# Two-layer gated cross-attention decoder with bit-plane FFN and routed experts

A Trainium2 kernel in Tile, and a series of changes to it. Each change is traced through the code, then its result is given.

The kernel keeps all four batches of `x` in `x_sb` and updates them in place, mostly through `add_to_x`. Layer 0 runs attention per batch and an FFN whose weights `w0` are built from bit planes, while `route` sorts batch 0's tokens into 128-row expert blocks. Layer 1 then runs 64 attention steps over batch, head group and head as a software pipeline, with the expert blocks for batch 0 slotted between steps by `moe_work`. TensorE does the matmuls into eight PSUM banks (`psA` 3, `psS` 2, `psT` 2, `psO` 1), ScalarE and VectorE evacuate them and compute the softmax, and GpSimd does the powers and indirect DMAs. Tile derives every semaphore from the order of accesses in the code and gives each tile a slot of its tag at its first write.

## The inputs

The reference program's inputs, by name, type and shape:

~~~text
x: float32 [4, 512, 512]
ctx_1024: float32 [4, 512, 256]
g_xattn: float32 [2]
g_ffn: float32 [2]
L0_xattn_Wq: float32 [128, 256]
L0_xattn_bq: float32 [128]
L0_xattn_Wk: float32 [128, 256]
L0_xattn_bk: float32 [128]
L0_ffn_pweight: float32 [512, 512, 4]
L0_ffn_nweight: float32 [512, 512, 4]
L0_ffn_exps: float32 [4]
L0_ffn_bexps: float32 [4]
L0_ffn_mask_weight: float32 [4]
L0_ffn_scale: float32 [1]
L0_ffn_pbias: float32 [512, 4]
L0_ffn_nbias: float32 [512, 4]
L0_ffn_biasscale: float32 [1]
L1_xattn_Wq: float32 [512, 2048]
L1_xattn_Wk: float32 [256, 2048]
L1_xattn_Wv: float32 [256, 2048]
L1_xattn_Wo: float32 [2048, 512]
L1_xattn_gq: float32 [128]
L1_xattn_gk: float32 [128]
L1_ffn_topk_idx: int32 [2, 256, 4]
L1_ffn_topk_weight: float32 [2, 256, 4]
L1_ffn_gate_weight: float32 [16, 352, 512]
L1_ffn_up_weight: float32 [16, 352, 512]
L1_ffn_down_weight: float32 [16, 512, 352]
~~~

## The kernel

This version passes the check below.

~~~python
from contextlib import ExitStack
import concourse.bass as bass
import concourse.tile as tile
from concourse import mybir
from concourse.masks import make_identity
from concourse._compat import with_exitstack
F32 = mybir.dt.float32
I32 = mybir.dt.int32
AF = mybir.ActivationFunctionType
ALU = mybir.AluOpType
AX = mybir.AxisListType
P = 128
NB = 4
S = 512
DM = 512
CD = 256
D = 128
H = 16
G = 2
NG = H // G
NE = 16
FF = 352
TOPK = 4
NBITS = 4
NC = S // P
KC = DM // P
CC = CD // P
FCH = [(0, 128), (128, 128), (256, 96)]
NSLOT = 2 * NE - 1
SPILL = 1
TB = 32
EPS = 1e-5
STEP = float(2**NBITS - 1)
MAGIC = 12582912.0
SMALL = {}
_at = 0
for _name, _n in (
    ("g_xattn", 2), ("g_ffn", 2), ("exps", NBITS), ("bexps", NBITS), ("mask", NBITS),
    ("scale", 1), ("biasscale", 1), ("bq", 1), ("bk", 1), ("gq", 1), ("gk", 1),
    ("pbias", KC * NBITS), ("nbias", KC * NBITS), ("topw", NC * TOPK),
):
    SMALL[_name] = (_at, _at + _n)
    _at += _n
NSMALL = _at
@with_exitstack
def tile_gated_decoder(
    ctx: ExitStack,
    tc: tile.TileContext,
    x_d: bass.AP,
    ctxT_d: bass.AP,
    small_d: bass.AP,
    topi_d: bass.AP,
    wq0_d: bass.AP,
    wk0_d: bass.AP,
    pw_d: bass.AP,
    nw_d: bass.AP,
    wq1_d: bass.AP,
    wk1_d: bass.AP,
    wv1_d: bass.AP,
    wo1_d: bass.AP,
    gate_d: bass.AP,
    up_d: bass.AP,
    down_d: bass.AP,
    out_d: bass.AP,
):
    nc = tc.nc
    const = ctx.enter_context(tc.tile_pool(name="const", bufs=1))
    work = ctx.enter_context(tc.tile_pool(name="work", bufs=2))
    tiny = ctx.enter_context(tc.tile_pool(name="tiny", bufs=8))
    psum = ctx.enter_context(tc.tile_pool(name="psum", bufs=2, space=bass.MemoryType.PSUM))
    dram = ctx.enter_context(tc.tile_pool(name="dram", bufs=1, space=bass.MemoryType.DRAM))
    layer0 = ExitStack()
    pool0 = layer0.enter_context(tc.tile_pool(name="layer0", bufs=2))
    def ps(tag, bufs):
        return psum.tile([P, 512], F32, tag=tag, bufs=bufs, name=tag)
    def ps_a():
        return ps("psA", 3)
    def ps_s():
        return ps("psS", 2)
    def ps_t():
        return ps("psT", 2)
    def ps_o():
        return ps("psO", 1)
    def big():
        return work.tile([P, 4, 512], F32, tag="big", bufs=2, name="big")
    def kvt():
        return work.tile([P, 4, 512], F32, tag="kv", bufs=2, name="kv")
    def lnt():
        return work.tile([P, KC, S], F32, tag="lnT", bufs=2, name="lnT")
    def row(tag, bufs):
        return work.tile([P, 512], F32, tag=tag, bufs=bufs, name=tag)
    def col(n, tag):
        return tiny.tile([P, n], F32, tag=tag, name=tag)
    small = const.tile([P, NSMALL], F32, name="small")
    nc.sync.dma_start(small, small_d)
    wq0 = const.tile([P, CC, D], F32, name="wq0")
    nc.sync.dma_start(wq0, wq0_d.rearrange("(c p) d -> p c d", p=P))
    wk0 = const.tile([P, CC, D], F32, name="wk0")
    nc.sync.dma_start(wk0, wk0_d.rearrange("(c p) d -> p c d", p=P))
    ctxT = const.tile([P, CC, NB * S], F32, name="ctxT")
    x_sb = const.tile([P, NB * NC, DM], F32, name="x_sb")
    ctxT_v = ctxT_d.rearrange("(c p) t -> p c t", p=P)
    x_v = x_d.rearrange("(t p) d -> p t d", p=P)
    out_v = out_d.rearrange("(t p) d -> p t d", p=P)
    for b in range(NB):
        nc.sync.dma_start(ctxT[:, :, b * S : (b + 1) * S], ctxT_v[:, :, b * S : (b + 1) * S])
        nc.sync.dma_start(x_sb[:, b * NC : (b + 1) * NC, :], x_v[:, b * NC : (b + 1) * NC, :])
    topi = const.tile([P, NC * TOPK], I32, name="topi")
    nc.sync.dma_start(topi, topi_d)
    ident = const.tile([P, P], F32, name="ident")
    make_identity(nc, ident)
    ones = const.tile([P, P], F32, name="ones")
    nc.gpsimd.memset(ones, 1.0)
    mhalf = const.tile([P, 16], F32, name="mhalf")
    nc.gpsimd.memset(mhalf, -0.5)
    def sm(name):
        lo, hi = SMALL[name]
        return small[:, lo:hi]
    tg = const.tile([P, 4], F32, name="tg")
    nc.scalar.activation(tg, small[:, 0:4], AF.Tanh)
    gqk = const.tile([P, 1], F32, name="gqk")
    nc.vector.tensor_scalar(gqk, sm("gq"), sm("gk"), float(D) ** -0.5, ALU.mult, ALU.mult)
    def rsqrt(out, v, n):
        nc.gpsimd.tensor_tensor(out, v, mhalf[:, :n], ALU.pow)
    def layernorm_rows(b):
        mv = tiny.tile([P, NC, 2], F32, tag="mv", name="mv")
        for c in range(NC):
            st = col(6, "st")
            nc.vector.bn_stats(st, x_sb[:, b * NC + c, :])
            nc.vector.bn_aggr(mv[:, c, :], st)
        ve = col(NC, "ve")
        nc.vector.tensor_scalar(ve, mv[:, :, 1], EPS, None, ALU.add)
        rs = col(NC, "rs")
        rsqrt(rs, ve, NC)
        return mv, rs
    def normalised(b, c, mv, rs):
        xn = row("xn", 2)
        nc.vector.tensor_scalar(
            xn, x_sb[:, b * NC + c, :], mv[:, c, 0:1], rs[:, c : c + 1], ALU.subtract, ALU.mult
        )
        return xn
    def layernorm_T(b):
        t = lnt()
        mv, rs = layernorm_rows(b)
        for c in range(NC):
            xn = normalised(b, c, mv, rs)
            pt = ps_t()
            for k in range(KC):
                nc.tensor.transpose(pt[:, k * P : (k + 1) * P], xn[:, k * P : (k + 1) * P], ident)
            nc.scalar.copy(
                t[:, :, c * P : (c + 1) * P], pt.rearrange("p (k q) -> p k q", k=KC)
            )
        return t
    def softmax(sc, scale=None):
        nmax = col(1, "nmax")
        nc.vector.tensor_reduce(nmax, sc, AX.X, ALU.max, negate=True)
        if scale is not None:
            sb = col(1, "sb")
            nc.vector.tensor_tensor(sb, nmax, scale, ALU.mult)
            nmax = sb
        e = row("prob", 4)
        den = col(1, "den")
        nc.scalar.activation(
            e, sc, AF.Exp, bias=nmax, scale=1.0 if scale is None else scale, accum_out=den
        )
        rden = col(1, "rden")
        nc.vector.reciprocal(rden, den)
        nc.vector.tensor_scalar(e, e, rden, None, ALU.mult)
        return e
    def transpose_probs(e, dst, c):
        pt = ps_t()
        for k in range(4):
            nc.tensor.transpose(pt[:, k * P : (k + 1) * P], e[:, k * P : (k + 1) * P], ident)
        src = pt.rearrange("p (k q) -> p k q", k=4)
        if c % 2:
            nc.scalar.copy(dst[:, :, c * P : (c + 1) * P], src)
        else:
            nc.vector.tensor_copy(dst[:, :, c * P : (c + 1) * P], src)
    def turn_probs(e, tP, c):
        nc.vector.transpose(
            tP[:, :, c, :], e.rearrange("p (j r) -> p j r", r=TB)
        )
    def move_probs(tP):
        pT = big()
        for t in range(P // TB):
            for g in range(P // TB):
                nc.sync.dma_start(
                    pT[t * TB : (t + 1) * TB, :, g * P : (g + 1) * P],
                    tP[g * TB : (g + 1) * TB, t :: P // TB].rearrange("r j c q -> r j (c q)"),
                )
        return pT
    def add_to_x(t, src, gate):
        nc.vector.scalar_tensor_tensor(x_sb[:, t, :], src, gate, x_sb[:, t, :], ALU.mult, ALU.add)
    def l0_scores(b):
        qk = []
        for w, bias in ((wq0, sm("bq")), (wk0, sm("bk"))):
            pp = ps_a()
            for c in range(CC):
                nc.tensor.matmul(
                    pp, w[:, c, :], ctxT[:, c, b * S : (b + 1) * S], start=(c == 0), stop=(c == CC - 1)
                )
            t = row("qT", 3)
            nc.vector.tensor_scalar(t, pp, bias, None, ALU.add)
            qk.append(t)
        es = []
        for c in range(NC):
            sc = ps_s()
            nc.tensor.matmul(sc, qk[0][:, c * P : (c + 1) * P], qk[1], start=True, stop=True)
            es.append(softmax(sc))
        return es
    def l0_apply(b, es):
        lx = layernorm_T(b)
        at = big()
        for c in range(NC):
            transpose_probs(es[c], at, c)
        for c in range(NC):
            pp = ps_a()
            for k in range(KC):
                nc.tensor.matmul(
                    pp, lx[:, k, c * P : (c + 1) * P], at[:, k, :], start=(k == 0), stop=(k == KC - 1)
                )
            add_to_x(b * NC + c, pp, tg[:, 0:1])
    em = const.tile([P, NBITS], F32, name="em")
    nc.scalar.activation(em, sm("mask"), AF.Tanh, scale=0.5)
    nc.vector.tensor_scalar(em, em, 1.0, 0.25, ALU.add, ALU.mult)
    nc.vector.tensor_tensor(em, em, sm("exps"), ALU.mult)
    nc.vector.tensor_scalar(em, em, sm("scale"), None, ALU.mult)
    w0 = kvt()
    pw_v = pw_d.rearrange("(c p) n o -> c p n o", p=P)
    nw_v = nw_d.rearrange("(c p) n o -> c p n o", p=P)
    HB = NBITS // 2
    def load_bits(i):
        c, n = divmod(i, 2)
        pw = pool0.tile([P, HB, DM], F32, tag="pw", name="pw")
        nw = pool0.tile([P, HB, DM], F32, tag="nw", name="nw")
        nc.sync.dma_start(pw, pw_v[c, :, n * HB : (n + 1) * HB, :])
        nc.sync.dma_start(nw, nw_v[c, :, n * HB : (n + 1) * HB, :])
        return pw, nw
    def weigh_bits(i, pw, nw):
        c, n = divmod(i, 2)
        nc.scalar.activation(pw, pw, AF.Tanh, scale=0.5)
        nc.scalar.activation(nw, nw, AF.Tanh, scale=0.5)
        nc.gpsimd.tensor_tensor(pw, pw, nw, ALU.subtract)
        for j in range(HB):
            bit = n * HB + j
            e = em[:, bit : bit + 1]
            if bit == 0:
                nc.vector.tensor_scalar(w0[:, c, :], pw[:, j, :], e, None, ALU.mult)
            else:
                nc.vector.scalar_tensor_tensor(
                    w0[:, c, :], pw[:, j, :], e, w0[:, c, :], ALU.mult, ALU.add
                )
    bits = {i: load_bits(i) for i in range(2)}
    es = l0_scores(0)
    for b in range(NB):
        nxt = l0_scores(b + 1) if b + 1 < NB else None
        l0_apply(b, es)
        es = nxt
        for i in (2 * b, 2 * b + 1):
            weigh_bits(i, *bits[i])
            if i + 2 < 2 * KC:
                bits[i + 2] = load_bits(i + 2)
    def bcast(ap, shape):
        return ap.to_broadcast(shape)
    tw = const.tile([P, NC * TOPK], F32, name="tw")
    nc.vector.tensor_scalar(tw, sm("topw"), tg[:, 3:4], 0.5, ALU.mult, ALU.mult)
    posi = const.tile([P, TOPK, NC], I32, name="posi")
    rowi = const.tile([P, NSLOT], I32, name="rowi")
    wrow = const.tile([P, KC + len(FCH), NE], I32, name="wrow")
    over = const.tile([P, 1], I32, name="over")
    list_d = dram.tile([NSLOT * P, 1], I32, name="list_d")
    xn_d = dram.tile([S, DM], F32, name="xn_d")
    y_d = dram.tile([NSLOT * P, DM], F32, name="y_d")
    def route():
        def small_tile(shape, tag, dtype=F32):
            return pool0.tile(shape, dtype, tag=tag, bufs=1, name=tag)
        CE = [P, NC, NE]
        lower = small_tile([P, P], "lower")
        nc.gpsimd.affine_select(
            lower, ones, [[1, P]], ALU.is_gt, 0.0, base=0, channel_multiplier=-1
        )
        ei = small_tile([P, NE], "ei", I32)
        nc.gpsimd.iota(ei, [[1, NE]], base=0, channel_multiplier=0)
        ef = small_tile([P, NE], "ef")
        nc.vector.tensor_copy(ef, ei)
        toki = small_tile([P, NC], "toki", I32)
        nc.gpsimd.iota(toki, [[P, NC]], base=0, channel_multiplier=1)
        parti = small_tile([P, 1], "parti", I32)
        nc.gpsimd.iota(parti, [[0, 1]], base=0, channel_multiplier=1)
        partf = small_tile([P, 1], "partf")
        nc.vector.tensor_copy(partf, parti)
        none = small_tile([P, NSLOT], "none", I32)
        nc.gpsimd.memset(none, 0)
        nc.gpsimd.dma_start(list_d.rearrange("(b p) o -> p (b o)", p=P), none)
        idx = small_tile([P, NC * TOPK], "idx")
        nc.vector.tensor_copy(idx, topi)
        idx_v = idx.rearrange("p (c k) -> p c k", k=TOPK)
        ef_b = ef.unsqueeze(1).broadcast_to(CE)
        hit = small_tile([P, TOPK, NC, NE], "hit")
        for k in range(TOPK):
            nc.vector.tensor_tensor(
                hit[:, k], ef_b, idx_v[:, :, k].unsqueeze(2).broadcast_to(CE), ALU.is_equal
            )
        m = small_tile(CE, "m")
        nc.vector.tensor_tensor(m, hit[:, 0], hit[:, 1], ALU.max)
        nc.vector.tensor_tensor(m, m, hit[:, 2], ALU.max)
        nc.vector.tensor_tensor(m, m, hit[:, 3], ALU.max)
        mf = m.rearrange("p c e -> p (c e)")
        pr = ps_o()
        nc.tensor.matmul(pr[:, 0 : NC * NE], lower, mf, start=True, stop=True)
        nc.tensor.matmul(pr[:, NC * NE : 2 * NC * NE], ones, mf, start=True, stop=True)
        both = small_tile([P, 2, NC, NE], "both")
        nc.vector.tensor_copy(both.rearrange("p a c e -> p (a c e)"), pr[:, 0 : 2 * NC * NE])
        rank, n = both[:, 0], small_tile([P, NE], "n")
        nc.vector.tensor_copy(n, both[:, 1, 0])
        for c in range(1, NC):
            nc.vector.tensor_tensor(rank[:, c], rank[:, c], n, ALU.add)
            nc.vector.tensor_tensor(n, n, both[:, 1, c], ALU.add)
        extra = small_tile([P, NE], "extra")
        nc.vector.tensor_scalar(extra, n, P + 0.5, None, ALU.is_ge)
        for j in (2, 3):
            nc.vector.scalar_tensor_tensor(extra, n, j * P + 0.5, extra, ALU.is_ge, ALU.add)
        upto = extra
        for sh in (1, 2, 4, 8):
            nxt = small_tile([P, NE], f"upto{sh}")
            nc.vector.tensor_copy(nxt[:, 0:sh], upto[:, 0:sh])
            nc.vector.tensor_tensor(nxt[:, sh:], upto[:, sh:], upto[:, : NE - sh], ALU.add)
            upto = nxt
        nc.vector.tensor_copy(over, upto[:, NE - 1 : NE])
        blk = small_tile(CE, "blk")
        nc.vector.tensor_scalar(blk, rank, P - 0.5, None, ALU.is_ge)
        for j in (2, 3):
            nc.vector.scalar_tensor_tensor(blk, rank, j * P - 0.5, blk, ALU.is_ge, ALU.add)
        off = small_tile([P, NE], "off")
        nc.vector.tensor_tensor(off, upto, extra, ALU.subtract)
        nc.vector.tensor_tensor(off, off, ef, ALU.subtract)
        nc.vector.tensor_scalar(off, off, float(NE - 1), None, ALU.add)
        jump = small_tile(CE, "jump")
        nc.vector.tensor_tensor(jump, blk, off.unsqueeze(1).broadcast_to(CE), ALU.add)
        isover = small_tile(CE, "isover")
        nc.vector.tensor_scalar(isover, blk, 0.5, None, ALU.is_ge)
        nc.vector.tensor_tensor(jump, jump, isover, ALU.mult)
        nc.vector.tensor_tensor(jump, jump, blk, ALU.subtract)
        nc.vector.tensor_tensor(jump, jump, ef_b, ALU.add)
        pos = small_tile(CE, "pos")
        nc.vector.scalar_tensor_tensor(
            pos.rearrange("p c e -> p (c e)"), jump.rearrange("p c e -> p (c e)"), float(P),
            rank.rearrange("p c e -> p (c e)"), ALU.mult, ALU.add,
        )
        posf = small_tile([P, TOPK, NC], "posf")
        for k in range(TOPK):
            nc.vector.tensor_tensor(hit[:, k], hit[:, k], pos, ALU.mult)
            nc.vector.tensor_reduce(posf[:, k], hit[:, k], AX.X, ALU.add)
        nc.vector.tensor_copy(posi, posf)
        KE = [P, NE, NE]
        cmp = small_tile(KE, "cmp")
        nc.vector.tensor_tensor(
            cmp, upto.unsqueeze(1).broadcast_to(KE), ef.unsqueeze(2).broadcast_to(KE), ALU.is_le
        )
        oe = small_tile([P, NE], "oe")
        nc.vector.tensor_reduce(oe, cmp, AX.X, ALU.add)
        nc.vector.tensor_scalar(oe, oe, float(NE - 1), None, ALU.min)
        oer = small_tile([P, KC + len(FCH), NE], "oer")
        for k in range(KC + len(FCH)):
            size, at = (DM, k * P) if k < KC else (FF, (k - KC) * P)
            nc.vector.tensor_scalar(oer[:, k], oe, float(size), partf, ALU.mult, ALU.add)
            nc.vector.tensor_scalar(oer[:, k], oer[:, k], float(at), None, ALU.add)
        nc.vector.tensor_copy(wrow, oer)
        for k in range(TOPK):
            for c in range(NC):
                nc.gpsimd.indirect_dma_start(
                    out=list_d[:, :],
                    out_offset=bass.IndirectOffsetOnAxis(ap=posi[:, k, c : c + 1], axis=0),
                    in_=toki[:, c : c + 1],
                    in_offset=None,
                )
        nc.gpsimd.dma_start(rowi, list_d.rearrange("(b p) o -> p (b o)", p=P))
    route()
    db = const.tile([P, KC, NBITS], F32, name="db")
    dbf = db.rearrange("p c n -> p (c n)")
    nc.vector.tensor_tensor(dbf, sm("pbias"), sm("nbias"), ALU.subtract)
    bcol = const.tile([P, KC], F32, name="bcol")
    lo = SMALL["bexps"][0]
    nc.vector.tensor_scalar(bcol, db[:, :, 0], small[:, lo : lo + 1], None, ALU.mult)
    for n in range(1, NBITS):
        nc.vector.scalar_tensor_tensor(
            bcol, db[:, :, n], small[:, lo + n : lo + n + 1], bcol, ALU.mult, ALU.add
        )
    nc.vector.tensor_scalar(bcol, bcol, -1.0, 1.0, ALU.max, ALU.min)
    nc.vector.tensor_scalar(bcol, bcol, STEP, None, ALU.mult)
    nc.vector.tensor_scalar(bcol, bcol, MAGIC, None, ALU.add)
    nc.vector.tensor_scalar(bcol, bcol, MAGIC, None, ALU.subtract)
    nc.vector.tensor_scalar(bcol, bcol, 1.0 / STEP, sm("biasscale"), ALU.mult, ALU.mult)
    nc.vector.tensor_scalar(bcol, bcol, tg[:, 2:3], None, ALU.mult)
    pb = ps_o()
    for c in range(KC):
        bb = tiny.tile([P, P], F32, tag="bb", bufs=2, name="bb")
        nc.vector.tensor_scalar(bb, ones, bcol[:, c : c + 1], None, ALU.mult)
        nc.tensor.matmul(pb[:, c * P : (c + 1) * P], bb, ident, start=True, stop=True)
    brow = row("y", 1)
    nc.vector.tensor_copy(brow, pb)
    for b in range(NB):
        lx = layernorm_T(b)
        for c in range(NC):
            t = b * NC + c
            nc.gpsimd.tensor_tensor(x_sb[:, t, :], x_sb[:, t, :], brow, ALU.add)
            pp = ps_a()
            for k in range(KC):
                nc.tensor.matmul(
                    pp, lx[:, k, c * P : (c + 1) * P], w0[:, k, :], start=(k == 0), stop=(k == KC - 1)
                )
            add_to_x(t, pp, tg[:, 2:3])
    layer0.close()
    moe = ctx.enter_context(tc.tile_pool(name="moe", bufs=1))
    lx1 = {0: layernorm_T(0)}
    wq_v = wq1_d.rearrange("(c p) n -> p c n", p=P)
    wk_v = wk1_d.rearrange("(c p) n -> p c n", p=P)
    wv_v = wv1_d.rearrange("(c p) n -> p c n", p=P)
    wo_v = wo1_d.rearrange("(h p) n -> p h n", p=P)
    GD = G * D
    weights = {}
    outs = {}
    pair = {}
    steps = [(b, g, h) for b in range(NB) for g in range(NG) for h in range(G)]
    def load_group(b, g):
        wq = work.tile([P, KC, GD], F32, tag="wq", name="wq")
        wkv = work.tile([P, CC, 2, GD], F32, tag="wkv", name="wkv")
        cols = slice(g * GD, (g + 1) * GD)
        nc.sync.dma_start(wkv[:, :, 0, :], wk_v[:, :, cols])
        nc.sync.dma_start(wkv[:, :, 1, :], wv_v[:, :, cols])
        nc.sync.dma_start(wq, wq_v[:, :, cols])
        weights[b, g] = (wq, wkv)
    def load_out(b, g):
        wo = work.tile([P, G, DM], F32, tag="wo", name="wo")
        nc.sync.dma_start(wo, wo_v[:, g * G : (g + 1) * G, :])
        outs[b, g] = wo
    def keys_values(b, g):
        wkv = weights[b, g][1]
        kv = kvt()
        for c in range(NC):
            pp = ps_a()
            for k in range(CC):
                nc.tensor.matmul(
                    pp,
                    ctxT[:, k, b * S + c * P : b * S + (c + 1) * P],
                    wkv[:, k, :, :].rearrange("p a n -> p (a n)"),
                    start=(k == 0),
                    stop=(k == CC - 1),
                )
            nc.scalar.copy(kv[:, c, :], pp)
        kpart = kv[:, :, 0:GD]
        ksq = work.tile([P, NC, GD], F32, tag="ksq", bufs=1, name="ksq")
        nc.scalar.activation(ksq, kpart, AF.Square)
        kss = col(NC * G, "kss")
        nc.vector.tensor_reduce(
            kss, ksq.rearrange("p c (h d) -> p (c h) d", h=G), AX.X, ALU.add
        )
        nc.vector.tensor_scalar(kss, kss, 1.0 / D, EPS, ALU.mult, ALU.add)
        rk = col(NC * G, "rk")
        rsqrt(rk, kss, NC * G)
        for c in range(NC):
            for h in range(G):
                seg = kv[:, c, h * D : (h + 1) * D]
                nc.vector.tensor_scalar(seg, seg, rk[:, c * G + h : c * G + h + 1], None, ALU.mult)
        oT = work.tile([P, G, S], F32, tag="oT", name="oT")
        pair[b, g] = [None, kv, oT]
    def keys_T(b, g):
        kv = pair[b, g][1]
        kT = work.tile([P, G, S], F32, tag="kT", name="kT")
        for h in range(G):
            pt = ps_t()
            for c in range(NC):
                nc.tensor.transpose(
                    pt[:, c * P : (c + 1) * P], kv[:, c, h * D : (h + 1) * D], ident
                )
            nc.vector.tensor_scalar(kT[:, h, :], pt, gqk, None, ALU.mult)
        pair[b, g][0] = kT
    def queries(b, g, h):
        wq = weights[b, g][0]
        pp = ps_a()
        for k in range(KC):
            nc.tensor.matmul(
                pp, wq[:, k, h * D : (h + 1) * D], lx1[b][:, k, :], start=(k == 0), stop=(k == KC - 1)
            )
        sq = row("sq", 2)
        nc.scalar.activation(sq, pp, AF.Square)
        qT = row("qT", 3)
        nc.scalar.copy(qT, pp)
        return qT, sq
    def query_scales(sq):
        pq = ps_o()
        for c in range(NC):
            nc.tensor.matmul(
                pq[:, c : c + 1], sq[:, c * P : (c + 1) * P], ones[:, 0:1], start=True, stop=True
            )
        v = col(NC, "qss")
        nc.vector.tensor_scalar(v, pq[:, 0:NC], 1.0 / D, EPS, ALU.mult, ALU.add)
        rq = col(NC, "rq")
        rsqrt(rq, v, NC)
        return rq
    def values(i, pT):
        b, g, h = steps[i]
        _, kv, oT = pair[b, g]
        po = ps_o()
        for k in range(NC):
            nc.tensor.matmul(
                po, kv[:, k, GD + h * D : GD + (h + 1) * D], pT[:, k, :], start=(k == 0), stop=(k == NC - 1)
            )
        nc.scalar.copy(
            oT[:, h, :].rearrange("p (c g r) -> p c g r", c=NC, r=TB),
            po.rearrange("p (g c r) -> p c g r", c=NC, r=TB),
        )
    def project(b, g):
        oT, wo = pair[b, g][2], outs[b, g]
        for c in range(NC):
            pp = ps_a()
            for j in range(G):
                nc.tensor.matmul(
                    pp, oT[:, j, c * P : (c + 1) * P], wo[:, j, :], start=(j == 0), stop=(j == G - 1)
                )
            add_to_x(b * NC + c, pp, tg[:, 1:2])
        if g == NG - 1 and b > 0:
            nc.sync.dma_start(
                out_v[:, b * NC : (b + 1) * NC, :], x_sb[:, b * NC : (b + 1) * NC, :]
            )
    gate_v = gate_d.rearrange("e i n -> (e i) n")
    up_v = up_d.rearrange("e i n -> (e i) n")
    down_v = down_d.rearrange("e i n -> (e i) n")
    def clear_rows():
        zero = row("y", 1)
        nc.vector.memset(zero, 0.0)
        for s in range(NE + SPILL, NSLOT):
            nc.sync.dma_start(y_d[s * P : (s + 1) * P, :], zero)
    def moe_rows():
        mv, rs = layernorm_rows(0)
        for c in range(NC):
            nc.sync.dma_start(xn_d[c * P : (c + 1) * P, :], normalised(0, c, mv, rs))
    def load_block(s):
        gu = moe.tile([P, 2, KC, FF], F32, tag="gu", name="gu")
        dn = moe.tile([P, len(FCH), DM], F32, tag="dn", name="dn")
        if s < NE:
            nc.sync.dma_start(gu[:, 0], gate_d[s].rearrange("(c p) n -> p c n", p=P))
            nc.sync.dma_start(gu[:, 1], up_d[s].rearrange("(c p) n -> p c n", p=P))
            nc.sync.dma_start(dn[:, 0:2, :], down_d[s, 0:256, :].rearrange("(c p) n -> p c n", p=P))
            nc.sync.dma_start(dn[:96, 2, :], down_d[s, 256:352, :])
        else:
            j = s - NE
            def gather(out, table, k, n):
                nc.gpsimd.indirect_dma_start(
                    out=out,
                    out_offset=None,
                    in_=table,
                    in_offset=bass.IndirectOffsetOnAxis(ap=wrow[:n, k, j : j + 1], axis=0),
                )
            for k in range(KC):
                gather(gu[:, 0, k, :], gate_v, k, P)
                gather(gu[:, 1, k, :], up_v, k, P)
            for f, (_, n) in enumerate(FCH):
                gather(dn[:n, f, :], down_v, KC + f, n)
        xg = row("xg", 1)
        nc.gpsimd.indirect_dma_start(
            out=xg,
            out_offset=None,
            in_=xn_d[:, :],
            in_offset=bass.IndirectOffsetOnAxis(ap=rowi[:, s : s + 1], axis=0),
        )
        return gu, dn, xg
    def hidden(gu, xg):
        pt = ps_t()
        for k in range(KC):
            nc.tensor.transpose(pt[:, k * P : (k + 1) * P], xg[:, k * P : (k + 1) * P], ident)
        xgT = row("xgT", 1)
        nc.scalar.copy(xgT, pt)
        pg, pu = ps_a(), ps_a()
        for a, pp in ((0, pg), (1, pu)):
            for k in range(KC):
                nc.tensor.matmul(
                    pp[:, :FF], xgT[:, k * P : (k + 1) * P], gu[:, a, k, :],
                    start=(k == 0), stop=(k == KC - 1),
                )
        hh = moe.tile([P, FF], F32, tag="hh", name="hh")
        nc.scalar.activation(hh, pg[:, :FF], AF.Tanh, scale=0.5)
        nc.vector.scalar_tensor_tensor(hh, hh, 1.0, pg[:, :FF], ALU.add, ALU.mult)
        nc.vector.tensor_tensor(hh, hh, pu[:, :FF], ALU.mult)
        return hh
    def down(s, hh, dn):
        pt = ps_t()
        for f, (lo, n) in enumerate(FCH):
            nc.tensor.transpose(pt[:n, f * P : (f + 1) * P], hh[:, lo : lo + n], ident)
        hT = moe.tile([P, len(FCH) * P], F32, tag="hT", name="hT")
        nc.scalar.copy(hT[:, 0 : 2 * P], pt[:, 0 : 2 * P])
        nc.scalar.copy(hT[:96, 2 * P :], pt[:96, 2 * P : 3 * P])
        py = ps_a()
        for f, (_, n) in enumerate(FCH):
            nc.tensor.matmul(
                py, hT[:n, f * P : (f + 1) * P], dn[:n, f, :],
                start=(f == 0), stop=(f == len(FCH) - 1),
            )
        y = row("y", 1)
        nc.vector.tensor_copy(y, py)
        nc.sync.dma_start(y_d[s * P : (s + 1) * P, :], y)
    def further(s):
        with tc.If(n_over[0] > s - NE):
            gu, dn, xg = load_block(s)
            down(s, hidden(gu, xg), dn)
            if s + 1 < NSLOT:
                further(s + 1)
    def add_rows(c):
        for k in range(TOPK):
            yg = row("y", 1)
            nc.gpsimd.indirect_dma_start(
                out=yg,
                out_offset=None,
                in_=y_d[:, :],
                in_offset=bass.IndirectOffsetOnAxis(ap=posi[:, k, c : c + 1], axis=0),
            )
            at = c * TOPK + k
            nc.vector.scalar_tensor_tensor(
                x_sb[:, c, :], yg, tw[:, at : at + 1], x_sb[:, c, :], ALU.mult, ALU.add
            )
        nc.sync.dma_start(out_v[:, c, :], x_sb[:, c, :])
    n_over = []
    def count_over():
        n_over.append(nc.values_load(over[0:1, 0:1], min_val=0, max_val=NE - 1))
    def moe_work():
        at, state = {}, {}
        first = NG * G + 3
        always = NE + SPILL
        def fetch(s):
            state[s] = load_block(s)
        def up(s):
            gu, dn, xg = state[s]
            state[s] = (hidden(gu, xg), dn)
        def finish(s):
            down(s, *state[s])
        at.setdefault(2, []).append(clear_rows)
        at.setdefault(first - 1, []).append(moe_rows)
        at.setdefault(first - 1, []).append(lambda: fetch(0))
        for s in range(always):
            i = first + 2 * s
            at.setdefault(i, []).append(lambda s=s: up(s))
            at.setdefault(i + 1, []).append(lambda s=s: finish(s))
            if s + 1 < always:
                at.setdefault(i + 1, []).append(lambda s=s: fetch(s + 1))
        last = first + 2 * always
        at.setdefault(last, []).append(count_over)
        at.setdefault(last, []).append(lambda: further(always))
        for c in range(NC):
            at.setdefault(last + 1 + c, []).append(lambda c=c: add_rows(c))
        return at
    load_group(0, 0)
    load_group(0, 1)
    load_out(0, 0)
    keys_values(0, 0)
    q_now = queries(0, 0, 0)
    keys_T(0, 0)
    r_now = query_scales(q_now[1])
    moved = {}
    work_at = moe_work()
    n = len(steps)
    for i in range(n + 2):
        if i - 2 >= 0:
            values(i - 2, moved.pop(i - 2))
        if i < n:
            qT, rq = q_now[0], r_now
            b, g, h = steps[i]
        if i + 1 < n:
            b1, g1, h1 = steps[i + 1]
            if h1 == 0:
                keys_values(b1, g1)
        if i - 2 >= 0 and steps[i - 2][2] == G - 1:
            project(*steps[i - 2][:2])
        if i + 1 < n:
            if h1 == 0:
                load_out(b1, g1)
            q_now = queries(b1, g1, h1)
            if h1 == 0:
                keys_T(b1, g1)
                if i + 1 + G < n:
                    load_group(*steps[i + 1 + G][:2])
            elif g1 == NG - 2 and b1 + 1 < NB:
                lx1[b1 + 1] = layernorm_T(b1 + 1)
        for f in work_at.get(i, ()):
            f()
        if i < n:
            kT = pair[b, g][0]
            tP = work.tile([P, S // TB, NC, TB], F32, tag="tP", bufs=1, name="tP")
            for c in range(NC):
                sc = ps_s()
                nc.tensor.matmul(sc, qT[:, c * P : (c + 1) * P], kT[:, h, :], start=True, stop=True)
                turn_probs(softmax(sc, rq[:, c : c + 1]), tP, c)
            moved[i] = move_probs(tP)
        if i + 1 < n:
            r_now = query_scales(q_now[1])
def _arrange(inputs):
    import numpy as np
    a = {k: np.asarray(v) for k, v in inputs.items()}
    def all_partitions(v):
        return np.broadcast_to(v.reshape(1, -1), (P, v.size))
    def on_partitions(v, chunks):
        return v.reshape(chunks, P, -1).transpose(1, 0, 2).reshape(P, -1)
    rep = {
        "g_xattn": a["g_xattn"], "g_ffn": a["g_ffn"], "exps": a["L0_ffn_exps"],
        "bexps": a["L0_ffn_bexps"], "mask": a["L0_ffn_mask_weight"], "scale": a["L0_ffn_scale"],
        "biasscale": a["L0_ffn_biasscale"],
    }
    parts = {k: all_partitions(v) for k, v in rep.items()}
    parts["bq"] = a["L0_xattn_bq"].reshape(P, 1)
    parts["bk"] = a["L0_xattn_bk"].reshape(P, 1)
    parts["gq"] = a["L1_xattn_gq"].reshape(P, 1)
    parts["gk"] = a["L1_xattn_gk"].reshape(P, 1)
    parts["pbias"] = on_partitions(a["L0_ffn_pbias"], KC)
    parts["nbias"] = on_partitions(a["L0_ffn_nbias"], KC)
    parts["topw"] = on_partitions(a["L1_ffn_topk_weight"].reshape(NC * P, TOPK), NC)
    arrays = {
        "x": a["x"].reshape(NB * S, DM),
        "ctxT": a["ctx_1024"].reshape(NB * S, CD).T,
        "small": np.concatenate([parts[k] for k in SMALL], axis=1),
        "topi": on_partitions(a["L1_ffn_topk_idx"].reshape(NC * P, TOPK), NC),
        "wq0": a["L0_xattn_Wq"].T,
        "wk0": a["L0_xattn_Wk"].T,
        "pw": a["L0_ffn_pweight"].transpose(1, 2, 0),
        "nw": a["L0_ffn_nweight"].transpose(1, 2, 0),
        "wq1": a["L1_xattn_Wq"],
        "wk1": a["L1_xattn_Wk"],
        "wv1": a["L1_xattn_Wv"],
        "wo1": a["L1_xattn_Wo"],
        "gate": a["L1_ffn_gate_weight"].transpose(0, 2, 1),
        "up": a["L1_ffn_up_weight"].transpose(0, 2, 1),
        "down": a["L1_ffn_down_weight"].transpose(0, 2, 1),
    }
    return {k: np.ascontiguousarray(v) for k, v in arrays.items()}
def kernel(**inputs):
    import concourse.bacc as _bacc
    from concourse.bass_utils import run_bass_kernel_spmd as _run
    nc = _bacc.Bacc("TRN2", target_bir_lowering=False, num_devices=1)
    arrays, args = {}, []
    for name, a in _arrange(inputs).items():
        arrays[f"in_{name}_dram"] = a
        args.append(
            nc.dram_tensor(
                f"in_{name}_dram", a.shape, mybir.dt.from_np(a.dtype), kind="ExternalInput"
            ).ap()
        )
    args.append(nc.dram_tensor("out_0_dram", (NB * S, DM), F32, kind="ExternalOutput").ap())
    with tile.TileContext(nc) as tc:
        tile_gated_decoder(tc, *args)
    r = _run(nc, [arrays], core_ids=[0])
    return r.results[0]["out_0_dram"].reshape(NB, S, DM)
~~~

## The check

Each version is built for the chip and then run in the instruction-level simulator with its race detector on. The run must end, and the outputs must be finite and agree with the reference within bounds. A version can fail by a data race (a PSUM bank conflict among them), a semaphore race, a deadlock, NaN or inf, wrong values, a read of memory that it has not written, or a refusal by the build. The simulator fills memory that was never written with NaN and refuses most reads of bytes that still belong to an earlier tile. Tile gives a tile its slot at its first write; tiles of one tag take their slots in the order in which the code first writes them, while other ready work may be reordered; a deadlock over slots is found when the kernel is built.

## Change 1, to the kernel above

~~~diff
--- before.py
+++ after.py
@@ -28,7 +28,6 @@
 FCH = [(0, 128), (128, 128), (256, 96)]
 NSLOT = 2 * NE - 1
 SPILL = 1
-TB = 32
 EPS = 1e-5
 STEP = float(2**NBITS - 1)
 MAGIC = 12582912.0
@@ -176,19 +175,6 @@
             nc.scalar.copy(dst[:, :, c * P : (c + 1) * P], src)
         else:
             nc.vector.tensor_copy(dst[:, :, c * P : (c + 1) * P], src)
-    def turn_probs(e, tP, c):
-        nc.vector.transpose(
-            tP[:, :, c, :], e.rearrange("p (j r) -> p j r", r=TB)
-        )
-    def move_probs(tP):
-        pT = big()
-        for t in range(P // TB):
-            for g in range(P // TB):
-                nc.sync.dma_start(
-                    pT[t * TB : (t + 1) * TB, :, g * P : (g + 1) * P],
-                    tP[g * TB : (g + 1) * TB, t :: P // TB].rearrange("r j c q -> r j (c q)"),
-                )
-        return pT
     def add_to_x(t, src, gate):
         nc.vector.scalar_tensor_tensor(x_sb[:, t, :], src, gate, x_sb[:, t, :], ALU.mult, ALU.add)
     def l0_scores(b):
@@ -419,22 +405,19 @@
     wo_v = wo1_d.rearrange("(h p) n -> p h n", p=P)
     GD = G * D
     weights = {}
-    outs = {}
     pair = {}
     steps = [(b, g, h) for b in range(NB) for g in range(NG) for h in range(G)]
     def load_group(b, g):
         wq = work.tile([P, KC, GD], F32, tag="wq", name="wq")
         wkv = work.tile([P, CC, 2, GD], F32, tag="wkv", name="wkv")
+        wo = work.tile([P, G, DM], F32, tag="wo", name="wo")
         cols = slice(g * GD, (g + 1) * GD)
         nc.sync.dma_start(wkv[:, :, 0, :], wk_v[:, :, cols])
         nc.sync.dma_start(wkv[:, :, 1, :], wv_v[:, :, cols])
         nc.sync.dma_start(wq, wq_v[:, :, cols])
-        weights[b, g] = (wq, wkv)
-    def load_out(b, g):
-        wo = work.tile([P, G, DM], F32, tag="wo", name="wo")
         nc.sync.dma_start(wo, wo_v[:, g * G : (g + 1) * G, :])
-        outs[b, g] = wo
-    def keys_values(b, g):
+        weights[b, g] = (wq, wkv, wo)
+    def keys_values(g, b):
         wkv = weights[b, g][1]
         kv = kvt()
         for c in range(NC):
@@ -462,10 +445,6 @@
             for h in range(G):
                 seg = kv[:, c, h * D : (h + 1) * D]
                 nc.vector.tensor_scalar(seg, seg, rk[:, c * G + h : c * G + h + 1], None, ALU.mult)
-        oT = work.tile([P, G, S], F32, tag="oT", name="oT")
-        pair[b, g] = [None, kv, oT]
-    def keys_T(b, g):
-        kv = pair[b, g][1]
         kT = work.tile([P, G, S], F32, tag="kT", name="kT")
         for h in range(G):
             pt = ps_t()
@@ -474,8 +453,9 @@
                     pt[:, c * P : (c + 1) * P], kv[:, c, h * D : (h + 1) * D], ident
                 )
             nc.vector.tensor_scalar(kT[:, h, :], pt, gqk, None, ALU.mult)
-        pair[b, g][0] = kT
-    def queries(b, g, h):
+        oT = work.tile([P, G, S], F32, tag="oT", name="oT")
+        pair[g, b] = (kT, kv, oT)
+    def queries(g, b, h):
         wq = weights[b, g][0]
         pp = ps_a()
         for k in range(KC):
@@ -498,20 +478,27 @@
         rq = col(NC, "rq")
         rsqrt(rq, v, NC)
         return rq
-    def values(i, pT):
+    def stage1(i):
         b, g, h = steps[i]
-        _, kv, oT = pair[b, g]
+        if h == 0:
+            if i + G < len(steps):
+                load_group(*steps[i + G][:2])
+            keys_values(g, b)
+        elif g == NG - 2 and b + 1 < NB:
+            lx1[b + 1] = layernorm_T(b + 1)
+        return queries(g, b, h)
+    def attend(i, es, pT):
+        b, g, h = steps[i]
+        _, kv, oT = pair[g, b]
         po = ps_o()
         for k in range(NC):
             nc.tensor.matmul(
                 po, kv[:, k, GD + h * D : GD + (h + 1) * D], pT[:, k, :], start=(k == 0), stop=(k == NC - 1)
             )
-        nc.scalar.copy(
-            oT[:, h, :].rearrange("p (c g r) -> p c g r", c=NC, r=TB),
-            po.rearrange("p (g c r) -> p c g r", c=NC, r=TB),
-        )
-    def project(b, g):
-        oT, wo = pair[b, g][2], outs[b, g]
+        nc.scalar.copy(oT[:, h, :], po)
+        if h < G - 1:
+            return
+        wo = weights[b, g][2]
         for c in range(NC):
             pp = ps_a()
             for j in range(G):
@@ -624,7 +611,7 @@
         n_over.append(nc.values_load(over[0:1, 0:1], min_val=0, max_val=NE - 1))
     def moe_work():
         at, state = {}, {}
-        first = NG * G + 3
+        first = NG * G + 2
         always = NE + SPILL
         def fetch(s):
             state[s] = load_block(s)
@@ -649,49 +636,34 @@
             at.setdefault(last + 1 + c, []).append(lambda c=c: add_rows(c))
         return at
     load_group(0, 0)
-    load_group(0, 1)
-    load_out(0, 0)
-    keys_values(0, 0)
-    q_now = queries(0, 0, 0)
-    keys_T(0, 0)
+    q_now = stage1(0)
     r_now = query_scales(q_now[1])
-    moved = {}
+    before = None
     work_at = moe_work()
-    n = len(steps)
-    for i in range(n + 2):
-        if i - 2 >= 0:
-            values(i - 2, moved.pop(i - 2))
-        if i < n:
+    for i in range(len(steps) + 1):
+        live = i < len(steps)
+        if live:
+            b, g, h = steps[i]
             qT, rq = q_now[0], r_now
-            b, g, h = steps[i]
-        if i + 1 < n:
-            b1, g1, h1 = steps[i + 1]
-            if h1 == 0:
-                keys_values(b1, g1)
-        if i - 2 >= 0 and steps[i - 2][2] == G - 1:
-            project(*steps[i - 2][:2])
-        if i + 1 < n:
-            if h1 == 0:
-                load_out(b1, g1)
-            q_now = queries(b1, g1, h1)
-            if h1 == 0:
-                keys_T(b1, g1)
-                if i + 1 + G < n:
-                    load_group(*steps[i + 1 + G][:2])
-            elif g1 == NG - 2 and b1 + 1 < NB:
-                lx1[b1 + 1] = layernorm_T(b1 + 1)
-        for f in work_at.get(i, ()):
-            f()
-        if i < n:
-            kT = pair[b, g][0]
-            tP = work.tile([P, S // TB, NC, TB], F32, tag="tP", bufs=1, name="tP")
-            for c in range(NC):
+            if i + 1 < len(steps):
+                q_now = stage1(i + 1)
+            for f in work_at.get(i, ()):
+                f()
+            kT = pair[g, b][0]
+        pT = big() if before is not None else None
+        es = []
+        for c in range(NC):
+            if live:
                 sc = ps_s()
                 nc.tensor.matmul(sc, qT[:, c * P : (c + 1) * P], kT[:, h, :], start=True, stop=True)
-                turn_probs(softmax(sc, rq[:, c : c + 1]), tP, c)
-            moved[i] = move_probs(tP)
-        if i + 1 < n:
+                es.append(softmax(sc, rq[:, c : c + 1]))
+            if before is not None:
+                transpose_probs(before[c], pT, c)
+        if i + 1 < len(steps):
             r_now = query_scales(q_now[1])
+        if before is not None:
+            attend(i - 1, before, pT)
+        before = es
 def _arrange(inputs):
     import numpy as np
     a = {k: np.asarray(v) for k, v in inputs.items()}
~~~

The change replaces the `turn_probs`/`move_probs` path and its two-step lag with `transpose_probs` on the tensor engine one step later, and folds the `wo` load into `load_group`. Two things are to be checked: whether each `prob` tile in `before` can be transposed and released without waiting on the softmax that takes its slot, and whether `moe_rows` still follows batch 0's last `add_to_x`.

The `prob` tag has four slots and a step writes four tiles, so the `AF.Exp` of step i, chunk c, needs the slot of `before[c]`, whose last reader, `transpose_probs(before[c], pT, c)`, is printed after it. That reader needs the finished tile of step i-1, `ident`, one of two `psT` banks, and a `big` slot that iteration i-2's `attend` gave back. None of these touches an `sc` or `e` of step i. Ready work may pass a write that waits for a slot, so the transposes run, `before[c]` is released and the `Exp` follows. The early `wo` load waits in the same one-way manner, for an `attend` two groups back that never reads it.

Steps 0 to 15 are batch 0. Step 15's `attend`, with its `add_to_x` on `x_sb` blocks 0 to 3, ends iteration 16. `first` is 8*2+2 = 18, so `moe_rows` runs in iteration 17. Its reads of those blocks follow the writes in the code, and Tile orders them so.

Verdict: it passes the check.

Result: the version passed the check.

## Change 2, on top of change 1

~~~diff
--- before.py
+++ after.py
@@ -157,7 +157,7 @@
             sb = col(1, "sb")
             nc.vector.tensor_tensor(sb, nmax, scale, ALU.mult)
             nmax = sb
-        e = row("prob", 4)
+        e = row("prob", 8)
         den = col(1, "den")
         nc.scalar.activation(
             e, sc, AF.Exp, bias=nmax, scale=1.0 if scale is None else scale, accum_out=den
~~~

The change raises the number of slots of the `prob` tag from four to eight. Two things are to be checked: whether the `work` pool with four more 2 KiB rows per partition fits in SBUF beside `const`, `tiny` and `layer0`, and whether each tile in `before` keeps its slot until `transpose_probs` has read it.

Rounded to 32 bytes, the `const` tiles take 53,568 bytes per partition, or 52.3 KiB, with `x_sb` at 32 KiB and `ctxT` at 16 KiB. `work` took 120 KiB; `prob` grows from 8 to 16 KiB, which makes 128. `tiny` takes 4 KiB. `layer0` takes 16 KiB for `pw` and `nw` and 5,792 bytes for the tiles of `route`, about 21.7 KiB. The sum is 206.0 KiB, and the SBUF page of the Trainium skill gives about 208 KiB usable. The `moe` pool opens after `layer0.close()` and needs 19.9 KiB, less than `layer0` returns.

A step writes four `prob` tiles, so with eight slots step i takes those of step i-2. The last readers of those tiles are the transposes in iteration i-1, printed earlier. The tiles in `before` belong to step i-1 and sit in the other four slots while step i's softmaxes write. Layer 0 follows the same count: batch b+1 takes the slots of batch b-1, which `l0_apply(b - 1)` has transposed. Each tile keeps its slot until it is read.

Verdict: it passes the check.

Result: the version passed the check.

## Change 3, to the kernel above

~~~diff
--- before.py
+++ after.py
@@ -158,7 +158,7 @@
             sb = col(1, "sb")
             nc.vector.tensor_tensor(sb, nmax, scale, ALU.mult)
             nmax = sb
-        e = row("prob", 4)
+        e = row("prob", 8)
         den = col(1, "den")
         nc.scalar.activation(
             e, sc, AF.Exp, bias=nmax, scale=1.0 if scale is None else scale, accum_out=den
~~~

The change raises the number of slots of the `prob` tag from four to eight, with `tP` still allocated in `work`. Two things are to be checked: whether `const`, `work`, `tiny` and `layer0` together fit in a partition of SBUF with the added rows, and whether each softmax tile keeps its slot until `turn_probs` or `transpose_probs` has read it.

`layer0` is entered while `const`, `work` and `tiny` are open and closes after the last layer-0 loop, so all four share a partition. `const` takes 52.3 KiB and `tiny` 4 KiB. In `work`, `big`, `kv` and `lnT` take 16 KiB each; `wq`, `wkv`, `wo`, `oT` and `kT` 8 each; `xn`, `sq` and `ksq` 4 each; `qT` 6; `y`, `xg` and `xgT` 2 each; `tP` 8; and `prob`, now eight 2 KiB rows, 16. That is 136 KiB, and 192.3 KiB for the three pools. The SBUF page of the Trainium skill gives about 208 KiB usable, so less than 16 KiB remain. `pw` and `nw` alone, two 4 KiB slots each, ask for 16 KiB, and the tiles of `route` add 5,792 bytes. `layer0` is short by about 6 KiB.

The slots themselves would serve: `turn_probs` reads each tile directly after its softmax, `l0_apply` transposes the layer-0 tiles, and a slot passes on only after its last reader. The program gets no addresses, because `layer0` cannot be placed.

Verdict: the build refuses it.

Result: the version was refused by the build.

~~~text
ValueError: Not enough space for pool "layer0" with 21.65625 kb per partition, max_allocated=0 in MemoryType.SB. There was 15.53125 kb per partition left
  Pool allocated at kernel.py:73
  line 747, in kernel: tile_gated_decoder(tc, *args)
~~~

## Change 4, on top of change 2

~~~diff
--- before.py
+++ after.py
@@ -620,7 +620,6 @@
             state[s] = (hidden(gu, xg), dn)
         def finish(s):
             down(s, *state[s])
-        at.setdefault(2, []).append(clear_rows)
         at.setdefault(first - 1, []).append(moe_rows)
         at.setdefault(first - 1, []).append(lambda: fetch(0))
         for s in range(always):
~~~

The change stops scheduling `clear_rows`, so no zeros are stored to the `y_d` blocks from `NE + SPILL` up. Two things are to be checked: whether every `y_d` row that `posi` names is written by `down`, in the fixed blocks or in `further`, before `add_rows` gathers it, and whether the gather from `y_d[:, :]` reads only the rows that `posi` names.

In `route`, `extra` is 1, 2 or 3 once an expert's count `n` passes 128, 256 or 384, `upto` is its running sum, and `over` is the total. A rank below 128 gives block e, in 0 to 15. A higher rank gives `jump` = `upto` - `extra` + 15, and adding the rank puts the row in block 16 + (`upto` - `extra`) + (`blk` - 1), so spilled rows fill blocks 16 to 15 + `over`. `down` always stores all 128 rows of blocks 0 to 16, since `always` is 17. `further(s)` stores block s when `n_over[0] > s - NE`, which covers 17 to 15 + `over`. Every row in `posi` is thus written. `further` stands in slot `last` and `add_rows` from `last + 1`, so Tile orders the gathers after these stores to `y_d`.

In `add_rows`, `in_=y_d[:, :]` is the table, and `IndirectOffsetOnAxis` takes one index per partition from `posi[:, k, c : c + 1]`: 128 rows of 512 values. A block past 15 + `over` is never indexed, so its unwritten bytes reach no `yg`.

Verdict: it passes the check.

Result: the version passed the check.

## Change 5, on top of change 2

~~~diff
--- before.py
+++ after.py
@@ -361,7 +361,6 @@
                     in_offset=None,
                 )
         nc.gpsimd.dma_start(rowi, list_d.rearrange("(b p) o -> p (b o)", p=P))
-    route()
     db = const.tile([P, KC, NBITS], F32, name="db")
     dbf = db.rearrange("p c n -> p (c n)")
     nc.vector.tensor_tensor(dbf, sm("pbias"), sm("nbias"), ALU.subtract)
@@ -386,6 +385,8 @@
     brow = row("y", 1)
     nc.vector.tensor_copy(brow, pb)
     for b in range(NB):
+        if b == 2:
+            route()
         lx = layernorm_T(b)
         for c in range(NC):
             t = b * NC + c
~~~

The change moves the call of `route()` from before the bias computation into the last layer-0 loop, ahead of batch 2. Two things are to be checked: whether `pr` can take the single `psO` slot there, with `pb` already copied to `brow`, and whether `route` still runs while `pool0` is open and before any reader of `posi`, `rowi`, `wrow` and `over`.

The `psO` tag has one slot, and its tiles are now first written in the order `pb`, `pr`, then the `pq` of `query_scales`. `pb` is last read by `nc.vector.tensor_copy(brow, pb)`, printed before the loop, and that copy needs only the four bias matmuls and the `y` slot. `layernorm_T` uses `psT` and the FFN matmuls use `psA`, so nothing in batches 0 and 1 holds `psO`. `pr` therefore follows the copy, and the copy into `both` frees it for `pq`.

`layer0.close()` stands after the loop over `b`, so the call at `b == 2` allocates its tiles from an open `pool0`, once, with the same tags and sizes. Inside `route` the zero store, the 16 scatters to `list_d` and the load of `rowi` keep their order. `posi` is otherwise read in `add_rows`, `rowi` and `wrow` in `load_block`, and `over` in `count_over`. All are called from the layer-1 steps, the earliest in iteration 17, so every one follows the writes in code order, and Tile makes the dependency.

Verdict: it passes the check.

Result: the version passed the check.
